# Separate completion semaphore for the last centred input chunk, and an earlier place for the per-group combine in the vector engine's mask loop

A Trainium2 kernel in raw Bass, reviewed for correctness before it was run.

## The reference

~~~python
import numpy as np
import jax
import jax.numpy as jnp
def _softmax(x, axis=-1):
    return jax.nn.softmax(x, axis=axis)
def _gelu(x):
    return jax.nn.gelu(x, approximate=True)
def _silu(x):
    return jax.nn.silu(x)
def _sigmoid(x):
    return jax.nn.sigmoid(x)
def _layernorm(x, axis=-1, eps=1e-05):
    m = jnp.mean(x, axis=axis, keepdims=True)
    v = jnp.var(x, axis=axis, keepdims=True)
    return (x - m) / jnp.sqrt(v + eps)
def _scatter_add(tgt, idx, src, axis=0):
    return tgt.at[idx].add(src)
def _segment_sum(src, seg, n):
    return jax.ops.segment_sum(src, seg, n)
kernel_name = 'mk_adj_preln_d1_adj_r2_0b76ef'
def setup_inputs(seed: int=0):
    np.random.seed(seed)
    _w = jnp.asarray
    def _rec_inputs():
        import jax
        import jax.numpy as jnp
        _gk = jax.random.key(seed)
        x = -0.0005207 + 1.001 * jax.random.normal(jax.random.fold_in(_gk, 1), (4096, 128), jnp.float32)
        _w = (1.0 + jnp.arange(4096, dtype=jnp.float32)) ** (-0.5)
        _w = _w / _w.mean()
        _pij = jnp.clip(0.00195312 * _w[:, None] * _w[None, :], 0.0, 1.0)
        _a = jax.random.uniform(jax.random.fold_in(_gk, 2), (4096, 4096)) < _pij
        adj = _a.astype(jnp.int32)
        return (x, adj)
    x, adj = _rec_inputs()
    def _L0_gnn_setup():
        import jax, jax.numpy as jnp
        import numpy as np
        N, IN_DIM, OUT_DIM = (4096, 128, 128)
        NEG_INF = -1000000000.0
        key = jax.random.key(seed)
        k1, k2, k3, k4 = jax.random.split(key, 4)
        X = jax.random.normal(k1, (N, IN_DIM), dtype=jnp.float32)
        A = jax.random.randint(k2, (N, N), 0, 2).astype(jnp.int32)
        W_fc = jax.random.normal(k3, (IN_DIM, OUT_DIM), dtype=jnp.float32) * (1.0 / np.sqrt(IN_DIM))
        b_fc = jnp.zeros((OUT_DIM,), dtype=jnp.float32)
        w_att = jax.random.normal(k4, (2 * OUT_DIM,), dtype=jnp.float32) * (1.0 / np.sqrt(2 * OUT_DIM))
        b_att = jnp.zeros((), dtype=jnp.float32)
        return {'X': X, 'A': A, 'W_fc': W_fc, 'b_fc': b_fc, 'w_att': w_att, 'b_att': b_att}
    _L0_gnn_all = _L0_gnn_setup()
    _L0_gnn_in = {k: v for k, v in _L0_gnn_all.items() if k in ('W_fc', 'b_fc', 'w_att', 'b_att')}
    del _L0_gnn_all
    return {'x': x, 'adj': adj, 'L0_gnn_W_fc': _L0_gnn_in['W_fc'], 'L0_gnn_b_fc': _L0_gnn_in['b_fc'], 'L0_gnn_w_att': _L0_gnn_in['w_att'], 'L0_gnn_b_att': _L0_gnn_in['b_att']}
def reference(x, adj, L0_gnn_W_fc, L0_gnn_b_fc, L0_gnn_w_att, L0_gnn_b_att):
    import jax
    import jax.numpy as jnp
    def _L0_gnn_ref(X, A, W_fc, b_fc, w_att, b_att):
        import jax, jax.numpy as jnp
        import numpy as np
        N, IN_DIM, OUT_DIM = (4096, 128, 128)
        NEG_INF = -1000000000.0
        H = X @ W_fc + b_fc
        d = H.shape[1]
        s_src = H @ w_att[:d]
        s_dst = H @ w_att[d:]
        scores = s_src[:, None] + s_dst[None, :] + b_att
        scores = jnp.where(A > 0, scores, jnp.float32(NEG_INF))
        alpha = jax.nn.softmax(scores, axis=1)
        return alpha @ H
    h = jnp.maximum(_layernorm(x, axis=-1), 0.0)
    x = x + _L0_gnn_ref(h, adj, L0_gnn_W_fc, L0_gnn_b_fc, L0_gnn_w_att, L0_gnn_b_att)
    return x
_drawn_inputs = setup_inputs
def setup_inputs(seed=0):
    import zlib
    import numpy as np
    out = dict(_drawn_inputs(seed))
    spreads = {'L0_gnn_b_fc': (0.0, 0.1)}
    factors = {}
    for name, (base, spread) in spreads.items():
        noise = np.random.default_rng([zlib.crc32(name.encode()), seed]).standard_normal(out[name].shape)
        drawn = base * np.exp(spread * noise) if base else spread * noise
        out[name] = jnp.asarray(drawn.astype(out[name].dtype))
    for name, factor in factors.items():
        out[name] = (out[name] * factor).astype(out[name].dtype)
    return out
~~~

## The kernel before

This version failed with a semaphore race:

~~~text
SemaphoreRace: DVE (I-636) increments semaphore 128:s_xc from 7 to 8 and is not ordered after PE (I-1175)'s wait for it >= 7, which can be met by Pool (I-241) (incremented it to 7) and also by this update: on hardware the wait may pass after either.
~~~

~~~python
from contextlib import ExitStack
import concourse.bass as bass
from concourse import mybir
P = 128
ALU = mybir.AluOpType
ACT = mybir.ActivationFunctionType
BF16 = mybir.dt.bfloat16
F32 = mybir.dt.float32
I32 = mybir.dt.int32
AX_X = mybir.AxisListType.X
RMAX = bass.bass_isa.ReduceOp.max
RADD = bass.bass_isa.ReduceOp.add
SUB = 4
NEG_INF = -1.0e9
EPS = 1.0e-5
MAX_SPREAD = 40.0
LOWEST_SCORE = -9.0e8
def gnn_kernel(nc, x, adj_t, adj, w_fc, w_fc_t, b_fc, w_att, a_att, b_att, out):
    N, D = x.shape
    T = N // P
    GROUPS, CHUNKS = adj_t.shape[0], adj_t.shape[1]
    Q = T // CHUNKS
    XP = T // Q
    UNITS = [(0, 1), (1, 2), (2, 4)] + [(t, t + Q) for t in range(Q, T, Q)]
    E = D + 2
    GC = 3 * D + 3
    assert D == P and GROUPS * SUB == T and XP == CHUNKS
    with ExitStack() as ctx:
        def sb(name, shape, dt):
            return ctx.enter_context(nc.sbuf_tensor(name, shape, dt))
        def sem(name):
            return ctx.enter_context(nc.semaphore(name))
        adj_int = sb("adj_int", [P, CHUNKS, SUB, Q * P], I32)
        mask = sb("mask", [P, CHUNKS, SUB, Q * P], BF16)
        G = sb("G", [P, T, GC + 1], BF16)
        xs = sb("xs", [P, T, D], F32)
        HS = sb("HS", [P, T, E], F32)
        xc = sb("xc", [P, 2, Q, D], F32)
        hT = sb("hT", [P, 2, Q, P], F32)
        rest = sb("rest", [P, 2, Q, D], F32)
        evac = sb("evac", [P, SUB, GC], F32)
        num = sb("num", [P, SUB, D], F32)
        w_ext = sb("w_ext", [P, E], F32)
        w_t = sb("w_t", [P, D], F32)
        a_sb = sb("a_sb", [P, 2], F32)
        b_row = sb("b_row", [P, D], F32)
        ident = sb("ident", [P, P], F32)
        neg1 = sb("neg1", [1, P], F32)
        sumH = sb("sumH", [P, D], F32)
        part = sb("part", [P, Q, D], F32)
        prod = sb("prod", [P, Q, D], F32)
        stats = sb("stats", [P, T, 6], F32)
        mean = sb("mean", [P, T], F32)
        dm = sb("dm", [P, T], F32)
        var = sb("var", [P, T], F32)
        rstd = sb("rstd", [P, T], F32)
        nhalf = sb("nhalf", [P, T], F32)
        rsq = sb("rsq", [P, T], F32)
        seed = sb("seed", [P, T], I32)
        d0 = sb("d0", [P, T], F32)
        wt = sb("wt", [P, T], F32)
        wrest = sb("wrest", [P, T], F32)
        wr = sb("wr", [P, T], F32)
        dmx = sb("dmx", [P, 1], F32)
        dtop = sb("dtop", [1, 1], F32)
        negD = sb("negD", [P, 1], F32)
        den = sb("den", [P, SUB], F32)
        emp = sb("emp", [P, SUB], F32)
        rden = sb("rden", [P, SUB], F32)
        sneg = sb("sneg", [P, 2], F32)
        snegr = sb("snegr", [P, 2], F32)
        a_row = sb("a_row", [P, 2, D], F32)
        ab = sb("ab", [P, 2, D], F32)
        ba = sb("ba", [P, 2], F32)
        batt = sb("batt", [P, 1], F32)
        s_full = sb("s_full", [P, T], F32)
        low = sb("low", [P, 2], F32)
        flag = sb("flag", [P, 1], I32)
        wide = adj_int[:].rearrange("p c s n -> p (c s n)").rearrange("p (b j) -> p b j", b=4)
        gen_adj = wide[:, 0, :]
        gen_d = wide[:, 1, :].bitcast(F32)
        gen_s = wide[:, 2, :].bitcast(F32)
        gen_p = wide[:, 3, :].bitcast(F32)
        gen_H = mask[:].rearrange("p c s n -> p (c s n)").bitcast(F32)[:, 0:T * D].rearrange("p (t d) -> p t d", t=T)
        d_full = sb("d_full", [P, T], F32)
        gen_x = sb("gen_x", [P, D], F32)
        gen_nmax = sb("gen_nmax", [P, 1], F32)
        gen_den = sb("gen_den", [P, 1], F32)
        gen_rden = sb("gen_rden", [P, 1], F32)
        d_line = nc.dram_tensor("d_line", [P, T], F32)
        bank = ctx.enter_context(nc.psum_tensor("bank", [P, 8, 512], F32))
        ps_T = [bank[:, i, :] for i in range(2)]
        ps_H = [bank[:, 2 + 2 * i:4 + 2 * i, 0:2 * E] for i in range(2)]
        ps_gen = bank[:, 2, 0:D]
        ps_wa = bank[:, 6, 0:2]
        ps_dmx = bank[0:1, 6, 128:256]
        ps_negD = bank[:, 7, 0:1]
        s_w = sem("s_w")
        s_b = sem("s_b")
        s_x = [sem(f"s_x{k}") for k in range(XP)]
        s_adj = [sem(f"s_adj{c}") for c in range(CHUNKS)]
        s_last = [sem(f"s_last{s}") for s in range(SUB)]
        s_id0 = sem("s_id0")
        s_id = sem("s_id")
        s_wa = sem("s_wa")
        s_wext = sem("s_wext")
        s_dve = sem("s_dve")
        s_stats = sem("s_stats")
        s_xc = sem("s_xc")
        s_T = sem("s_T")
        s_hT = sem("s_hT")
        s_H = sem("s_H")
        s_HS = sem("s_HS")
        s_dmx = sem("s_dmx")
        s_dmxT = sem("s_dmxT")
        s_dtop = sem("s_dtop")
        s_psD = sem("s_psD")
        s_negD = sem("s_negD")
        s_wt = sem("s_wt")
        s_wr = sem("s_wr")
        s_wparts = sem("s_wparts")
        s_g1 = sem("s_g1")
        s_rest = sem("s_rest")
        s_g2 = sem("s_g2")
        s_g3 = sem("s_g3")
        s_mask = sem("s_mask")
        s_chunk = sem("s_chunk")
        s_evac = sem("s_evac")
        s_comb = sem("s_comb")
        s_res = sem("s_res")
        s_mean = sem("s_mean")
        s_sumH = sem("s_sumH")
        s_pool = sem("s_pool")
        s_xb = sem("s_xb")
        s_out = sem("s_out")
        s_ab = sem("s_ab")
        s_sneg = sem("s_sneg")
        s_snegr = sem("s_snegr")
        s_flag = sem("s_flag")
        g_d = sem("g_d")
        g_dline = sem("g_dline")
        g_dB = sem("g_dB")
        g_row = sem("g_row")
        g_read = sem("g_read")
        g_dve = sem("g_dve")
        g_score = sem("g_score")
        g_prob = sem("g_prob")
        g_T = sem("g_T")
        g_pT = sem("g_pT")
        g_mm = sem("g_mm")
        g_res = sem("g_res")
        g_out = sem("g_out")
        x_v = x.rearrange("(p t) d -> p t d", p=P)
        out_v = out.rearrange("(p t) d -> p t d", p=P)
        adj_v = adj.rearrange("(p t) j -> p t j", p=P)
        block = ctx.enter_context(nc.Block())
        @block.sync
        def _(sp):
            for k in range(XP):
                sp.dma_start(xs[:, k * Q:(k + 1) * Q, :], x_v[:, k * Q:(k + 1) * Q, :]).then_inc(s_x[k], 16)
                if k == 0:
                    sp.dma_start(w_t[:], w_fc_t).then_inc(s_w, 16)
                    sp.dma_start(a_sb[:], a_att).then_inc(s_w, 16)
                    sp.dma_start(w_ext[:, 0:D], w_fc).then_inc(s_w, 16)
            sp.dma_start(b_row[:], b_fc.partition_broadcast(P)).then_inc(s_b, 16)
            sp.dma_start(a_row[:].rearrange("p c d -> p (c d)"), w_att.partition_broadcast(P)).then_inc(s_ab, 16)
            sp.dma_start(batt[:], b_att.partition_broadcast(P)).then_inc(s_ab, 16)
            for c in range(CHUNKS):
                sp.dma_start(adj_int[:, c], adj_t[0, c]).then_inc(s_adj[c], 16)
            with sp.Fori(1, GROUPS - 1) as g:
                for c in range(CHUNKS):
                    sp.wait_ge(s_mask, (g - 1) * CHUNKS + c + 1)
                    sp.dma_start(adj_int[:, c], adj_t[bass.ds(g, 1), c].rearrange("o p s n -> (o p) s n")).then_inc(s_adj[c], 16)
            for c in range(CHUNKS):
                sp.wait_ge(s_mask, (GROUPS - 2) * CHUNKS + c + 1)
                if c < CHUNKS - 1:
                    sp.dma_start(adj_int[:, c], adj_t[GROUPS - 1, c]).then_inc(s_adj[c], 16)
            for s in range(SUB):
                sp.dma_start(adj_int[:, CHUNKS - 1, s], adj_t[GROUPS - 1, CHUNKS - 1][:, s]).then_inc(s_last[s], 16)
            sp.wait_ge(s_flag, 1)
            general = sp.value_load(flag[0:1, 0:1], min_val=0, max_val=1)
            with sp.If(general != 0):
                sp.wait_ge(g_d, 1)
                sp.dma_start(d_line.ap(), d_full[:]).then_inc(g_dline, 16)
                sp.wait_ge(g_dline, 16)
                sp.dma_start(gen_d, d_line.ap().rearrange("p t -> (p t)").partition_broadcast(P)).then_inc(g_dB, 16)
                sp.wait_ge(s_out, 16 * (GROUPS - 1 + SUB))
                with sp.Fori(0, T) as s:
                    sp.wait_ge(g_read, s + 1)
                    sp.dma_start(gen_adj, adj_v[:, bass.ds(s, 1), :].rearrange("p o j -> p (o j)")).then_inc(g_row, 16)
                    sp.dma_start(gen_x[:], x_v[:, bass.ds(s, 1), :].rearrange("p o d -> p (o d)")).then_inc(g_row, 16)
                    sp.wait_ge(g_res, s + 1)
                    sp.dma_start(out_v[:, bass.ds(s, 1), :].rearrange("p o d -> p (o d)"), gen_x[:]).then_inc(g_out, 16)
                    sp.wait_ge(g_out, s * 16 + 16)
                    sp.sem_inc(g_read, 1)
            sp.end_ifs()
        @block.gpsimd
        def _(pool):
            nc.gpsimd.memset(neg1[:], -1.0)
            nc.gpsimd.memset(ident[:], 0.0).then_inc(s_id0, 1)
            pool.wait_ge(s_id0, 1)
            nc.gpsimd.affine_select(out=ident[:], in_=ident[:], compare_op=ALU.not_equal, fill=1.0, base=0,
                                    pattern=[[-1, P]], channel_multiplier=1).then_inc(s_id, 1)
            for k in range(XP - 1):
                pool.wait_ge(s_mean, k + 1)
                if k >= 2:
                    pool.wait_ge(s_T, k - 1)
                nc.gpsimd.tensor_tensor(xc[:, k % 2], xs[:, k * Q:(k + 1) * Q, :],
                                        mean[:, k * Q:(k + 1) * Q].unsqueeze(2).to_broadcast([P, Q, D]),
                                        ALU.subtract).then_inc(s_xc, 1)
            pool.wait_ge(s_wt, 1)
            nc.gpsimd.tensor_copy(G[:, :, 3 * D], wt[:]).then_inc(s_pool, 1)
            pool.wait_ge(s_pool, 1)
            nc.gpsimd.tensor_tensor(wrest[:], wt[:], G[:, :, 3 * D], ALU.subtract).then_inc(s_pool, 1)
            pool.wait_ge(s_pool, 2)
            nc.gpsimd.tensor_copy(G[:, :, 3 * D + 1], wrest[:]).then_inc(s_pool, 1)
            pool.wait_ge(s_pool, 3)
            nc.gpsimd.tensor_tensor(G[:, :, 3 * D + 2], wrest[:], G[:, :, 3 * D + 1],
                                    ALU.subtract).then_inc(s_wparts, 1)
            for u, (t0, t1) in enumerate(UNITS):
                pool.wait_ge(s_g2, u + 1)
                nc.gpsimd.tensor_tensor(G[:, t0:t1, 2 * D:3 * D], rest[:, u % 2, 0:t1 - t0],
                                        G[:, t0:t1, D:2 * D], ALU.subtract).then_inc(s_g3, 1)
            pool.wait_ge(s_sneg, 1)
            nc.gpsimd.partition_all_reduce(snegr[:], sneg[:], P, RMAX).then_inc(s_snegr, 1)
            step = 3
            pool.wait_ge(s_g3, len(UNITS))
            for k in range(XP):
                dst = part if k == 0 else prod
                nc.gpsimd.tensor_tensor(dst[:], HS[:, k * Q:(k + 1) * Q, 0:D],
                                        rstd[:, k * Q:(k + 1) * Q].unsqueeze(2).to_broadcast([P, Q, D]),
                                        ALU.mult).then_inc(s_pool, 1)
                step += 1
                pool.wait_ge(s_pool, step)
                if k > 0:
                    nc.gpsimd.tensor_tensor(part[:], part[:], prod[:], ALU.add).then_inc(s_pool, 1)
                    step += 1
                    pool.wait_ge(s_pool, step)
            half = Q // 2
            while half >= 1:
                nc.gpsimd.tensor_tensor(part[:, 0:half], part[:, 0:half], part[:, half:2 * half],
                                        ALU.add).then_inc(s_pool, 1)
                step += 1
                pool.wait_ge(s_pool, step)
                half //= 2
            nc.gpsimd.partition_all_reduce(sumH[:], part[:, 0, :], P, RADD).then_inc(s_sumH, 1)
            pool.wait_ge(s_b, 16)
            pool.wait_ge(s_xc, XP)
            for g in range(GROUPS):
                rows = xs[:, g * SUB:(g + 1) * SUB, :]
                nc.gpsimd.tensor_tensor(rows, rows, b_row[:].unsqueeze(1).to_broadcast([P, SUB, D]),
                                        ALU.add).then_inc(s_xb, 1)
        @block.scalar
        def _(act):
            for k in range(XP + 1):
                if k < XP:
                    act.wait_ge(s_T, k + 1)
                    if k >= 2:
                        act.wait_ge(s_H, k - 1)
                    nc.scalar.activation(hT[:, k % 2].rearrange("p q n -> p (q n)"), ps_T[k % 2], ACT.Relu).then_inc(s_hT, 1)
                if k >= 1:
                    act.wait_ge(s_H, k)
                    nc.scalar.copy(HS[:, (k - 1) * Q:k * Q, :].rearrange("p (b u) e -> p b (u e)", b=2),
                                   ps_H[(k - 1) % 2]).then_inc(s_HS, 1)
            act.wait_ge(s_negD, 1)
            nc.scalar.activation(wt[:], d0[:], ACT.Exp, bias=negD[:]).then_inc(s_wt, 1)
            act.wait_ge(s_wr, 1)
            for u in range(len(UNITS) + 1):
                if u < len(UNITS):
                    for t in range(*UNITS[u]):
                        last = nc.scalar.activation(G[:, t, 0:D], HS[:, t, 0:D], ACT.Copy, scale=wr[:, t:t + 1])
                    last.then_inc(s_g1, 1)
                if u >= 1:
                    t0, t1 = UNITS[u - 1]
                    act.wait_ge(s_rest, u)
                    nc.scalar.copy(G[:, t0:t1, D:2 * D], rest[:, (u - 1) % 2, 0:t1 - t0]).then_inc(s_g2, 1)
            def empty_banks(g, half, products_done):
                act.wait_ge(s_chunk, products_done)
                act.wait_ge(s_comb, g + 1)
                for s in range(SUB):
                    nc.scalar.copy(evac[:, s, :], bank[:, half * SUB + s, 0:GC]).then_inc(s_evac, 1)
                act.wait_ge(s_res, g + 1)
                rows = bass.ds(g * SUB, SUB)
                act.dma_start(out_v[:, rows, :], xs[:, rows, :]).then_inc(s_out, 16)
            with act.Fori(0, GROUPS // 2 - 1) as pair:
                for half in range(2):
                    empty_banks(pair * 2 + half, half, (pair * 2 + half + 1) * CHUNKS)
            empty_banks(GROUPS - 2, 0, (GROUPS - 1) * CHUNKS)
            act.wait_ge(s_comb, GROUPS)
            for s in range(SUB):
                act.wait_ge(s_chunk, GROUPS * CHUNKS - 1 + s + 1)
                nc.scalar.copy(evac[:, s, :], bank[:, SUB + s, 0:GC]).then_inc(s_evac, 1)
            for s in range(SUB):
                act.wait_ge(s_res, GROUPS - 1 + s + 1)
                row = (GROUPS - 1) * SUB + s
                act.dma_start(out_v[:, row, :], xs[:, row, :]).then_inc(s_out, 16)
            act.wait_ge(s_out, 16 * (GROUPS - 1 + SUB))
            act.wait_ge(s_flag, 1)
            general = act.value_load(flag[0:1, 0:1], min_val=0, max_val=1)
            with act.If(general != 0):
                with act.Fori(0, T) as s:
                    act.wait_ge(g_score, s + 1)
                    nc.scalar.activation(gen_p, gen_s, ACT.Exp, bias=gen_nmax[:],
                                         accum_out=gen_den[:]).then_inc(g_prob, 1)
                    for k in range(XP):
                        act.wait_ge(g_T, s * XP + k + 1)
                        if k >= 2:
                            act.wait_ge(g_mm, s * XP + k - 1)
                        nc.scalar.copy(hT[:, k % 2].rearrange("p q n -> p (q n)"), ps_T[k % 2]).then_inc(g_pT, 1)
            act.end_ifs()
        @block.vector
        def _(dve):
            chain = [0]
            def link(ins):
                chain[0] += 1
                ins.then_inc(s_dve, 1)
                dve.wait_ge(s_dve, chain[0])
            def means(k):
                dve.wait_ge(s_x[k], 16)
                for t in range(k * Q, (k + 1) * Q):
                    last = nc.vector.bn_stats(stats[:, t, :], xs[:, t, :])
                last.then_inc(s_stats, 1)
            def masks(g, c):
                dve.wait_ge(s_adj[c], (g + 1) * 16)
                return nc.vector.tensor_scalar(mask[:, c].rearrange("p s n -> p (s n)"),
                                               adj_int[:, c].rearrange("p s n -> p (s n)"), 0.0, None, ALU.is_gt)
            def rest_of(u):
                dve.wait_ge(s_g1, u + 1)
                if u >= 2:
                    dve.wait_ge(s_g3, u - 1)
                t0, t1 = UNITS[u]
                for t in range(t0, t1):
                    last = nc.vector.scalar_tensor_tensor(out=rest[:, u % 2, t - t0, :], in0=HS[:, t, 0:D],
                                                          scalar=wr[:, t:t + 1], in1=G[:, t, 0:D],
                                                          op0=ALU.mult, op1=ALU.subtract)
                last.then_inc(s_rest, 1)
            nc.vector.memset(den[:], 0.0).then_inc(s_comb, 1)
            nc.vector.memset(emp[:], 0.0).then_inc(s_evac, 1)
            dve.wait_ge(s_wa, 1)
            nc.vector.tensor_copy(w_ext[:, D:E], ps_wa).then_inc(s_wext, 1)
            means(0)
            for k in range(XP):
                if k + 1 < XP:
                    means(k + 1)
                tiles = slice(k * Q, (k + 1) * Q)
                dve.wait_ge(s_stats, k + 1)
                link(nc.vector.tensor_tensor(dm[:, tiles], stats[:, tiles, 4], stats[:, tiles, 1], ALU.subtract))
                nc.vector.scalar_tensor_tensor(out=mean[:, tiles], in0=dm[:, tiles], scalar=0.5,
                                               in1=stats[:, tiles, 1], op0=ALU.mult, op1=ALU.add).then_inc(s_mean, 1)
            dve.wait_ge(s_mean, XP)
            dve.wait_ge(s_T, XP - 2)
            for q in range(Q):
                t = (XP - 1) * Q + q
                last = nc.vector.tensor_scalar(xc[:, (XP - 1) % 2, q, :], xs[:, t, :], mean[:, t:t + 1], None,
                                               ALU.subtract)
            last.then_inc(s_xc, 1)
            link(nc.vector.tensor_tensor(var[:], stats[:, :, 2], stats[:, :, 5], ALU.add))
            link(nc.vector.scalar_tensor_tensor(out=dm[:], in0=dm[:], scalar=0.25, in1=dm[:],
                                                op0=ALU.mult, op1=ALU.mult))
            link(nc.vector.tensor_scalar(var[:], var[:], 1.0 / D, EPS, ALU.mult, ALU.add))
            link(nc.vector.tensor_tensor(var[:], var[:], dm[:], ALU.add))
            link(nc.vector.tensor_scalar(seed[:], var[:].bitcast(I32), 1, None, ALU.logical_shift_right))
            link(nc.vector.tensor_scalar(rstd[:].bitcast(I32), seed[:], -1.0, float(0x5F3759DF),
                                         ALU.mult, ALU.add))
            link(nc.vector.tensor_scalar(nhalf[:], var[:], -0.5, None, ALU.mult))
            for _ in range(3):
                link(nc.vector.tensor_tensor(rsq[:], rstd[:], rstd[:], ALU.mult))
                link(nc.vector.tensor_tensor(rsq[:], rsq[:], nhalf[:], ALU.mult))
                link(nc.vector.scalar_tensor_tensor(out=rstd[:], in0=rsq[:], scalar=1.5, in1=rstd[:],
                                                    op0=ALU.add, op1=ALU.mult))
            masks(0, 0).then_inc(s_mask, 1)
            dve.wait_ge(s_HS, XP)
            link(nc.vector.tensor_tensor(d0[:], HS[:, :, D + 1], rstd[:], ALU.mult))
            nc.vector.reduce_max(dmx[:], d0[:], AX_X).then_inc(s_dmx, 1)
            dve.wait_ge(s_dmxT, 1)
            nc.vector.reduce_max(dtop[:], ps_dmx, AX_X).then_inc(s_dtop, 1)
            dve.wait_ge(s_psD, 1)
            nc.vector.tensor_copy(negD[:], ps_negD).then_inc(s_negD, 1)
            masks(0, 1).then_inc(s_mask, 1)
            dve.wait_ge(s_wt, 1)
            nc.vector.tensor_tensor(wr[:], wt[:], rstd[:], ALU.mult).then_inc(s_wr, 1)
            dve.wait_ge(s_wr, 1)
            for u in range(len(UNITS)):
                rest_of(u)
                c = u - len(UNITS) + CHUNKS
                if c >= 2:
                    masks(0, c).then_inc(s_mask, 1)
            dve.wait_ge(s_ab, 32)
            dve.wait_ge(s_b, 16)
            for i in range(2):
                last = nc.vector.tensor_tensor(ab[:, i, :], a_row[:, i, :], b_row[:], ALU.mult)
            link(last)
            link(nc.vector.tensor_reduce(ba[:], ab[:], AX_X, ALU.add))
            link(nc.vector.tensor_tensor(s_full[:], HS[:, :, D], rstd[:], ALU.mult))
            link(nc.vector.tensor_scalar(s_full[:], s_full[:], ba[:, 0:1], None, ALU.add))
            nc.vector.tensor_reduce(sneg[:, 0:1], d0[:], AX_X, ALU.min, negate=True)
            nc.vector.tensor_reduce(sneg[:, 1:2], s_full[:], AX_X, ALU.min, negate=True).then_inc(s_sneg, 1)
            dve.wait_ge(s_snegr, 1)
            link(nc.vector.tensor_scalar(low[:, 0:1], snegr[:, 0:1], negD[:], MAX_SPREAD,
                                         ALU.subtract, ALU.is_le))
            link(nc.vector.tensor_tensor(low[:, 1:2], ba[:, 1:2], batt[:], ALU.add))
            link(nc.vector.tensor_scalar(low[:, 1:2], low[:, 1:2], snegr[:, 0:1], snegr[:, 1:2],
                                         ALU.subtract, ALU.subtract))
            link(nc.vector.scalar_tensor_tensor(out=low[:, 0:1], in0=low[:, 1:2], scalar=LOWEST_SCORE,
                                                in1=low[:, 0:1], op0=ALU.is_ge, op1=ALU.mult))
            nc.vector.tensor_scalar(flag[:], low[:, 0:1], 0.0, None, ALU.is_equal).then_inc(s_flag, 1)
            before_loop = chain[0]
            per_group = 5 + SUB
            def combine(g, base):
                def step(i, ins):
                    ins.then_inc(s_dve, 1)
                    dve.wait_ge(s_dve, base + i)
                dve.wait_ge(s_evac, (g + 1) * SUB + 1)
                step(1, nc.vector.tensor_tensor(num[:], evac[:, :, 0:D], evac[:, :, D:2 * D], ALU.add))
                step(2, nc.vector.tensor_tensor(num[:], num[:], evac[:, :, 2 * D:3 * D], ALU.add))
                nc.vector.tensor_reduce(den[:], evac[:, :, 3 * D:3 * D + 3], AX_X, ALU.add).then_inc(s_comb, 1)
                dve.wait_ge(s_comb, g + 2)
                step(3, nc.vector.tensor_scalar(emp[:], den[:], 0.0, None, ALU.is_equal))
                step(4, nc.vector.tensor_tensor(den[:], emp[:], den[:], ALU.add))
                step(5, nc.vector.reciprocal(rden[:], den[:]))
                dve.wait_ge(s_xb, g + 1)
                for s in range(SUB):
                    row = xs[:, bass.ds(g * SUB + s, 1), :].rearrange("p o d -> p (o d)")
                    ins = nc.vector.scalar_tensor_tensor(out=row, in0=num[:, s, :], scalar=rden[:, s:s + 1],
                                                         in1=row, op0=ALU.mult, op1=ALU.add)
                    ins.then_inc(s_dve, 1)
                dve.wait_ge(s_dve, base + 5 + SUB)
                for s in range(SUB):
                    row = xs[:, bass.ds(g * SUB + s, 1), :].rearrange("p o d -> p (o d)")
                    ins = nc.vector.scalar_tensor_tensor(out=row, in0=sumH[:], scalar=emp[:, s:s + 1],
                                                         in1=row, op0=ALU.mult, op1=ALU.add)
                ins.then_inc(s_res, 1)
            def combine_bank(s, base):
                def step(i, ins):
                    ins.then_inc(s_dve, 1)
                dve.wait_ge(s_evac, (GROUPS - 1) * SUB + s + 2)
                row = xs[:, (GROUPS - 1) * SUB + s, :]
                col = slice(s, s + 1)
                step(1, nc.vector.tensor_reduce(den[:, col], evac[:, s, 3 * D:3 * D + 3], AX_X, ALU.add))
                step(2, nc.vector.tensor_tensor(num[:, s, :], evac[:, s, 0:D], evac[:, s, D:2 * D], ALU.add))
                dve.wait_ge(s_dve, base + 1)
                step(3, nc.vector.tensor_scalar(emp[:, col], den[:, col], 0.0, None, ALU.is_equal))
                dve.wait_ge(s_dve, base + 2)
                step(4, nc.vector.tensor_tensor(num[:, s, :], num[:, s, :], evac[:, s, 2 * D:3 * D], ALU.add))
                dve.wait_ge(s_dve, base + 3)
                step(5, nc.vector.tensor_tensor(den[:, col], emp[:, col], den[:, col], ALU.add))
                step(6, nc.vector.scalar_tensor_tensor(out=row, in0=sumH[:], scalar=emp[:, col], in1=row,
                                                       op0=ALU.mult, op1=ALU.add))
                dve.wait_ge(s_dve, base + 5)
                step(7, nc.vector.reciprocal(rden[:, col], den[:, col]))
                dve.wait_ge(s_dve, base + 7)
                nc.vector.scalar_tensor_tensor(out=row, in0=num[:, s, :], scalar=rden[:, col], in1=row,
                                               op0=ALU.mult, op1=ALU.add).then_inc(s_res, 1)
            dve.wait_ge(s_sumH, 1)
            nc.vector.tensor_scalar(sumH[:], sumH[:], 1.0 / N, None, ALU.mult).then_inc(s_dve, 1)
            dve.wait_ge(s_dve, before_loop + 1)
            before_loop += 1
            with dve.Fori(1, GROUPS - 1) as g:
                for c in range(CHUNKS):
                    dve.wait_ge(s_chunk, (g - 1) * CHUNKS + c + 1)
                    masks(g, c).then_inc(s_mask, 1)
                    if c == CHUNKS - 2:
                        combine(g - 1, before_loop + (g - 1) * per_group)
            for c in range(CHUNKS - 1):
                dve.wait_ge(s_chunk, (GROUPS - 2) * CHUNKS + c + 1)
                masks(GROUPS - 1, c).then_inc(s_mask, 1)
            combine(GROUPS - 2, before_loop + (GROUPS - 2) * per_group)
            for s in range(SUB):
                dve.wait_ge(s_last[s], 16)
                nc.vector.tensor_scalar(mask[:, CHUNKS - 1, s], adj_int[:, CHUNKS - 1, s], 0.0, None,
                                        ALU.is_gt).then_inc(s_mask, 1)
            for s in range(SUB):
                combine_bank(s, before_loop + (GROUPS - 1) * per_group + s * 7)
            dve.wait_ge(s_flag, 1)
            general = dve.value_load(flag[0:1, 0:1], min_val=0, max_val=1)
            with dve.If(general != 0):
                dve.wait_ge(s_res, GROUPS - 1 + SUB)
                nc.vector.tensor_scalar(d_full[:], d0[:], ba[:, 1:2], None, ALU.add).then_inc(g_d, 1)
                for t in range(T):
                    last = nc.vector.scalar_tensor_tensor(out=gen_H[:, t, :], in0=HS[:, t, 0:D],
                                                          scalar=rstd[:, t:t + 1], in1=b_row[:],
                                                          op0=ALU.mult, op1=ALU.add)
                last.then_inc(g_read, 1)
                dve.wait_ge(g_read, 1)
                dve.wait_ge(g_dB, 16)
                with dve.Fori(0, T) as s:
                    dve.wait_ge(g_row, s * 32 + 32)
                    nc.vector.tensor_scalar(gen_s, gen_d, s_full[:, bass.ds(s, 1)], batt[:],
                                            ALU.add, ALU.add).then_inc(g_dve, 1)
                    dve.wait_ge(g_dve, s * 5 + 1)
                    nc.vector.scalar_tensor_tensor(out=gen_p, in0=gen_adj, scalar=0.0, in1=gen_s,
                                                   op0=ALU.is_gt, op1=ALU.mult).then_inc(g_dve, 1)
                    dve.wait_ge(g_dve, s * 5 + 2)
                    nc.vector.tensor_scalar(gen_s, gen_adj, 0.0, 1.0, ALU.is_gt, ALU.subtract).then_inc(g_dve, 1)
                    dve.wait_ge(g_dve, s * 5 + 3)
                    nc.vector.scalar_tensor_tensor(out=gen_s, in0=gen_s, scalar=-NEG_INF, in1=gen_p,
                                                   op0=ALU.mult, op1=ALU.add).then_inc(g_dve, 1)
                    dve.wait_ge(g_dve, s * 5 + 4)
                    nc.vector.tensor_reduce(gen_nmax[:], gen_s, AX_X, ALU.max, negate=True).then_inc(g_score, 1)
                    dve.wait_ge(g_prob, s + 1)
                    nc.vector.reciprocal(gen_rden[:], gen_den[:]).then_inc(g_dve, 1)
                    dve.wait_ge(g_dve, s * 5 + 5)
                    dve.wait_ge(g_mm, s * XP + XP)
                    nc.vector.scalar_tensor_tensor(out=gen_x[:], in0=ps_gen, scalar=gen_rden[:], in1=gen_x[:],
                                                   op0=ALU.mult, op1=ALU.add).then_inc(g_res, 1)
            dve.end_ifs()
        @block.tensor
        def _(pe):
            pe.wait_ge(s_w, 48)
            nc.tensor.matmul(ps_wa, w_t[:], a_sb[:], start=True, stop=True).then_inc(s_wa, 1)
            pe.wait_ge(s_id, 1)
            pe.wait_ge(s_wext, 1)
            for k in range(XP + 1):
                if k < XP:
                    pe.wait_ge(s_xc, k + 1)
                    if k >= 2:
                        pe.wait_ge(s_hT, k - 1)
                    for q in range(Q):
                        last = nc.tensor.transpose(ps_T[k % 2][:, q * P:(q + 1) * P], xc[:, k % 2, q, :], ident[:])
                    last.then_inc(s_T, 1)
                if k >= 1:
                    j = k - 1
                    pe.wait_ge(s_hT, j + 1)
                    if j >= 2:
                        pe.wait_ge(s_HS, j - 1)
                    for q in range(Q):
                        last = nc.tensor.matmul(ps_H[j % 2][:, q // 2, (q % 2) * E:(q % 2 + 1) * E],
                                                hT[:, j % 2, q, :], w_ext[:], start=True, stop=True)
                    last.then_inc(s_H, 1)
            pe.wait_ge(s_dmx, 1)
            nc.tensor.transpose(ps_dmx, dmx[:], ident[:]).then_inc(s_dmxT, 1)
            pe.wait_ge(s_dtop, 1)
            nc.tensor.matmul(ps_negD, neg1[:], dtop[:], start=True, stop=True).then_inc(s_psD, 1)
            pe.wait_ge(s_wparts, 1)
            def products(g, half, c):
                pe.wait_ge(s_mask, g * CHUNKS + c + 1)
                for q in range(Q):
                    t = c * Q + q
                    if t in [t0 for t0, _ in UNITS]:
                        pe.wait_ge(s_g3, [t0 for t0, _ in UNITS].index(t) + 1)
                    for s in range(SUB):
                        last = nc.tensor.matmul(bank[:, half * SUB + s, 0:GC], mask[:, c, s, q * P:(q + 1) * P],
                                                G[:, t, 0:GC], start=(t == 0), stop=(t == T - 1))
                last.then_inc(s_chunk, 1)
            with pe.Fori(0, GROUPS // 2 - 1) as pair:
                for c in range(CHUNKS):
                    products(pair * 2, 0, c)
                pe.wait_ge(s_evac, pair * (2 * SUB) + 1)
                for c in range(CHUNKS):
                    products(pair * 2 + 1, 1, c)
                pe.wait_ge(s_evac, pair * (2 * SUB) + SUB + 1)
            for c in range(CHUNKS):
                products(GROUPS - 2, 0, c)
            pe.wait_ge(s_evac, (GROUPS - 2) * SUB + 1)
            for c in range(CHUNKS - 1):
                products(GROUPS - 1, 1, c)
            for s in range(SUB):
                pe.wait_ge(s_mask, GROUPS * CHUNKS - 1 + s + 1)
                for q in range(Q):
                    t = (CHUNKS - 1) * Q + q
                    last = nc.tensor.matmul(bank[:, SUB + s, 0:GC], mask[:, CHUNKS - 1, s, q * P:(q + 1) * P],
                                            G[:, t, 0:GC], start=False, stop=(t == T - 1))
                last.then_inc(s_chunk, 1)
            pe.wait_ge(s_flag, 1)
            general = pe.value_load(flag[0:1, 0:1], min_val=0, max_val=1)
            with pe.If(general != 0):
                with pe.Fori(0, T) as s:
                    pe.wait_ge(g_prob, s + 1)
                    pe.wait_ge(g_read, s + 1)
                    prob = gen_p.rearrange("m (p t) -> m t p", t=T)
                    for k in range(XP + 1):
                        if k < XP:
                            pe.wait_ge(g_pT, s * XP + k - 1) if k >= 2 else None
                            for q in range(Q):
                                last = nc.tensor.transpose(ps_T[k % 2][:, q * P:(q + 1) * P],
                                                           prob[:, k * Q + q, :], ident[:])
                            last.then_inc(g_T, 1)
                        if k >= 1:
                            j = k - 1
                            pe.wait_ge(g_pT, s * XP + j + 1)
                            for q in range(Q):
                                last = nc.tensor.matmul(ps_gen, hT[:, j % 2, q, :], gen_H[:, j * Q + q, :],
                                                        start=(j == 0 and q == 0), stop=(j == XP - 1 and q == Q - 1))
                            last.then_inc(g_mm, 1)
            pe.end_ifs()
def kernel(x, adj, L0_gnn_W_fc, L0_gnn_b_fc, L0_gnn_w_att, L0_gnn_b_att):
    import numpy as np
    import concourse.bacc as bacc
    from concourse.bass_utils import run_bass_kernel_spmd
    x, adj = np.asarray(x), np.asarray(adj)
    w, b = np.asarray(L0_gnn_W_fc), np.asarray(L0_gnn_b_fc)
    a, b_att = np.asarray(L0_gnn_w_att), np.asarray(L0_gnn_b_att)
    n, d = x.shape
    tiles = n // P
    chunks = 8
    adj_t = np.ascontiguousarray(
        adj.reshape(P, tiles // SUB, SUB, P, chunks, tiles // chunks).transpose(1, 4, 3, 2, 5, 0)
    ).reshape(tiles // SUB, chunks, P, SUB, tiles // chunks * P)
    arrays = {
        "x": x, "adj_t": adj_t, "adj": adj, "w_fc": w, "w_fc_t": np.ascontiguousarray(w.T), "b_fc": b,
        "w_att": a, "a_att": np.ascontiguousarray(a.reshape(2, d).T), "b_att": b_att.reshape(1),
    }
    nc = bacc.Bacc("TRN2", target_bir_lowering=False, num_devices=1)
    ins = [nc.dram_tensor(k, v.shape, mybir.dt.from_np(v.dtype), kind="ExternalInput").ap() for k, v in arrays.items()]
    out = nc.dram_tensor("out", x.shape, mybir.dt.from_np(x.dtype), kind="ExternalOutput").ap()
    gnn_kernel(nc, *ins, out)
    return run_bass_kernel_spmd(nc, [arrays], core_ids=[0]).results[0]["out"]
~~~

## The change

The last centred chunk of `xc` is produced by the Vector engine while the first seven come from GpSimd, so the two producers get separate semaphores and the tensor engine waits on whichever one matches the chunk. The combine of the previous group moves from the seventh mask chunk to the fourth, in the loop and in the unrolled last group. Half of the next group's masks are then ready while the combine waits for its evacuation, and the other half are built afterwards while the tensor engine works through the first half.

~~~diff
--- before.py
+++ after.py
@@ -106,8 +106,9 @@
         s_wext = sem("s_wext")
         s_dve = sem("s_dve")
         s_stats = sem("s_stats")
         s_xc = sem("s_xc")
+        s_xc_last = sem("s_xc_last")
         s_T = sem("s_T")
         s_hT = sem("s_hT")
         s_H = sem("s_H")
         s_HS = sem("s_HS")
@@ -244,9 +245,10 @@
                 pool.wait_ge(s_pool, step)
                 half //= 2
             nc.gpsimd.partition_all_reduce(sumH[:], part[:, 0, :], P, RADD).then_inc(s_sumH, 1)
             pool.wait_ge(s_b, 16)
-            pool.wait_ge(s_xc, XP)
+            pool.wait_ge(s_xc, XP - 1)
+            pool.wait_ge(s_xc_last, 1)
             for g in range(GROUPS):
                 rows = xs[:, g * SUB:(g + 1) * SUB, :]
                 nc.gpsimd.tensor_tensor(rows, rows, b_row[:].unsqueeze(1).to_broadcast([P, SUB, D]),
                                         ALU.add).then_inc(s_xb, 1)
@@ -352,9 +354,9 @@
             for q in range(Q):
                 t = (XP - 1) * Q + q
                 last = nc.vector.tensor_scalar(xc[:, (XP - 1) % 2, q, :], xs[:, t, :], mean[:, t:t + 1], None,
                                                ALU.subtract)
-            last.then_inc(s_xc, 1)
+            last.then_inc(s_xc_last, 1)
             link(nc.vector.tensor_tensor(var[:], stats[:, :, 2], stats[:, :, 5], ALU.add))
             link(nc.vector.scalar_tensor_tensor(out=dm[:], in0=dm[:], scalar=0.25, in1=dm[:],
                                                 op0=ALU.mult, op1=ALU.mult))
             link(nc.vector.tensor_scalar(var[:], var[:], 1.0 / D, EPS, ALU.mult, ALU.add))
@@ -458,14 +460,15 @@
             with dve.Fori(1, GROUPS - 1) as g:
                 for c in range(CHUNKS):
                     dve.wait_ge(s_chunk, (g - 1) * CHUNKS + c + 1)
                     masks(g, c).then_inc(s_mask, 1)
-                    if c == CHUNKS - 2:
+                    if c == CHUNKS // 2 - 1:
                         combine(g - 1, before_loop + (g - 1) * per_group)
             for c in range(CHUNKS - 1):
                 dve.wait_ge(s_chunk, (GROUPS - 2) * CHUNKS + c + 1)
                 masks(GROUPS - 1, c).then_inc(s_mask, 1)
-            combine(GROUPS - 2, before_loop + (GROUPS - 2) * per_group)
+                if c == CHUNKS // 2 - 1:
+                    combine(GROUPS - 2, before_loop + (GROUPS - 2) * per_group)
             for s in range(SUB):
                 dve.wait_ge(s_last[s], 16)
                 nc.vector.tensor_scalar(mask[:, CHUNKS - 1, s], adj_int[:, CHUNKS - 1, s], 0.0, None,
                                         ALU.is_gt).then_inc(s_mask, 1)
@@ -511,9 +514,12 @@
             pe.wait_ge(s_id, 1)
             pe.wait_ge(s_wext, 1)
             for k in range(XP + 1):
                 if k < XP:
-                    pe.wait_ge(s_xc, k + 1)
+                    if k < XP - 1:
+                        pe.wait_ge(s_xc, k + 1)
+                    else:
+                        pe.wait_ge(s_xc_last, 1)
                     if k >= 2:
                         pe.wait_ge(s_hT, k - 1)
                     for q in range(Q):
                         last = nc.tensor.transpose(ps_T[k % 2][:, q * P:(q + 1) * P], xc[:, k % 2, q, :], ident[:])
~~~

## The check

The check is the build for the chip, then a run in the instruction-level simulator with its race detector on. The run must end, and the outputs must be finite and agree with the reference within bounds. The ways it can end:

A. it passes
B. a data race: two accesses to the same memory (SBUF, PSUM or DRAM) that nothing orders, a PSUM bank conflict among them
C. a semaphore race: a wait that different increments can meet, or an increment or clear that is not ordered with a wait and can change what the wait sees
D. deadlock or hang: instructions wait on each other for ever, whether the build finds the cycle, the simulator stops, or the run times out
E. NaN or inf turns up in an output or on the way
F. wrong values: finite, but they differ from the reference by more than the check allows
G. a read of memory that was never written or still holds another tile's data, or an access out of bounds
H. the build refuses the kernel: no space, an operand or instruction that the hardware rules do not allow, or a check of the builder such as low-precision accumulation
I. the chip stops the program with an error

## The review, before the run

Sizes: T=32, GROUPS=8, CHUNKS=XP=8, Q=4, SUB=4, and UNITS has 10 entries.

**`s_xc` and `s_xc_last`.** GpSimd alone now raises `s_xc`, from 0 to 7. PE waits for k+1 with k=0..6, then for `s_xc_last` >= 1. The last chunk goes into `xc` slot 1, last used by k=5. `dve.wait_ge(s_T, XP - 2)` waits for 6, so the k=5 transposes have finished. GpSimd waits for `s_xc` >= 7 and `s_xc_last` >= 1 before overwriting `xs`, which covers every centring read. The reported semaphore race is closed.

**Moved combine, liveness.** At g, c=3, the Vector engine waits for `s_evac` >= 4g+1. ACT needs `s_chunk` >= 8g for that, so PE must finish chunks 4..7 of group g-1. Their masks were built one trip earlier, so PE does not need the waiting engine. ACT also needs `s_comb` >= g, which the memset or combine(g-2) supplies. The unrolled group behaves the same way: combine(6) waits for `s_evac` >= 29, which needs `s_chunk` >= 56. There is no cycle.

**Moved combine, reuse.**
- The four last-chunk masks overwrite `mask[:, 7]`, which group 6 read. combine(6) still precedes them, and its evacuation wait implies `s_chunk` >= 56.
- `evac` is rewritten only after `act.wait_ge(s_comb, g + 1)`, which follows all of the previous combine's reads of it.
- `emp` and `num` are safe across groups because ACT waits for `s_res` before the next evacuation.

**Counts.**
- `s_mask` ends at 56+7+4=67, and PE's last wait is 67.
- `s_chunk` ends at 63+4=67, and ACT's last wait is 67.
- `s_comb` reaches 8, which ACT waits for before the last group.
- `s_dve` rises by 9 per combine and 7 per `combine_bank`, matching the bases.
- `s_adj[c]` reaches 128 for c<7; chunk 7 of the last group uses `s_last`.

**`s_evac` with two producers.** The Vector engine's memset takes it to 1, then ACT raises it. PE's first wait is for 1. ACT's first increment needs `s_chunk` >= 8, hence masks that the Vector engine issues after that memset. The two increments are therefore ordered, and ACT's cannot stand in for the memset's.

**PSUM.** Banks 0..3 and 4..7 alternate, with each reuse behind an `s_evac` wait. In the tail, ACT reads bank 4+s only after that bank's own `s_chunk` increment. The setup uses of the banks are drained through `s_hT`, `s_dmx`, `s_dtop` and `s_wparts`.

**`xs` and `s_xb`, the least trusted place.** GpSimd adds the bias in place, `nc.gpsimd.tensor_tensor(rows, rows, b_row...)`, once per group, taking `s_xb` to 8. The only consumer wait is `dve.wait_ge(s_xb, g + 1)` inside `combine`. That function now runs for g=0..6, so the largest value waited for is 7.

Group 7 goes through `combine_bank`, which waits only for `s_evac` and `s_dve`. It reads and writes `row = xs[:, (GROUPS - 1) * SUB + s, :]`, rows 28..31. Those are exactly the rows of GpSimd's eighth add.

No indirect path closes this. The eighth add is GpSimd's last instruction, and nothing waits for its increment to 8. `s_sumH` is raised before the adds. ACT and PE never wait on `s_xb`. The Trainium skill's big-picture architecture page says engines run in parallel and synchronise only through semaphores, so the two accesses are unordered.

In simulated time the add finishes long before the tail, so the values would probably be right. A detector that judges by ordering should still report it. The earlier message tied a wait for 7 to the increment that reached 7, so a wait for 7 should not be credited with the eighth add. The earlier failure came at the start of the run and could have hidden this one. The diff leaves it untouched.

**Numerics.** Row sums, the empty-row mean and the bias are unchanged. Moving the combine alters no arithmetic. The fallback branch should not be taken for these inputs.

Chances: A 23%, B 64%, C 6%, D 2%, E 1%, F 2%, G 1%, H 1%, I 0%.

Forecast: B

## The result

The version failed with a data race.

~~~text
RaceCondition: Single-core race (core 0)
READ(xs) without proper synchronization with prior op WRITE(xs) which is Pool instruction #60, but this READ is only synchronized with Pool instructions through #59.
Prior Instruction I-318 :  PL TensorTensor out=[dt.float32@xs_set+3584:[[4096, 128], [1, 512]]] in=[dt.float32@xs_set+3584:[[4096, 128], [1, 512]], dt.float32@b_row_set:[[128, 128], [0, 4], [1, 128]]] op=AluOpType.add  update:S[s_xb]++1
Current Instruction I-962 : DVE TensorScalarPtr out=[dt.float32@xs_set+3584:[[4096, 128], [1, 128]]] in=[dt.float32@sumH_set:[[128, 128], [1, 128]], dt.float32@emp_set:[[4, 128], [1, 1]], dt.float32@xs_set+3584:[[4096, 128], [1, 128]]] op0=AluOpType.mult reverse0=False op1=AluOpType.add reverse1=False apply_transpose=False is_tensor_scalar_addr=False is_scalar_tensor_tensor=True is_tensor_tensor_scan=False negate_second_output=False  update:S[s_dve]++1
~~~

## The repair

A later version passed the same check. Against the failing version:

~~~diff
--- before.py
+++ after.py
@@ -472,6 +472,7 @@
                 dve.wait_ge(s_last[s], 16)
                 nc.vector.tensor_scalar(mask[:, CHUNKS - 1, s], adj_int[:, CHUNKS - 1, s], 0.0, None,
                                         ALU.is_gt).then_inc(s_mask, 1)
+            dve.wait_ge(s_xb, GROUPS)
             for s in range(SUB):
                 combine_bank(s, before_loop + (GROUPS - 1) * per_group + s * 7)
             dve.wait_ge(s_flag, 1)
~~~

## Why

The fault is a missing wait on `s_xb` before the tail of the last group.

GpSimd adds the bias to `xs` in place, once per group: `nc.gpsimd.tensor_tensor(rows, rows, b_row[:]...).then_inc(s_xb, 1)` over `range(GROUPS)`. With GROUPS = 8, `s_xb` ends at 8. Group 7 covers rows 28 to 31, which begin at element 7 × 4 × 128 = 3584 of a partition and span 512 elements. That is the output `xs_set+3584` with `[1, 512]` in the message, so the prior write is the eighth add.

The only wait on `s_xb` in the failing version is `dve.wait_ge(s_xb, g + 1)` inside `combine`. `combine` runs for g = 0 to 5 from the loop (`combine(g - 1, ...)` for g = 1 to 6) and for g = 6 from `combine(GROUPS - 2, ...)`. The largest value waited for is therefore 7, which the seventh add supplies. That fits the message, in which the read is synchronised with Pool through #59 while the write is #60.

Group 7 goes through `combine_bank`, whose waits name only `s_evac` and `s_dve`. Its step 6 reads `row = xs[:, (GROUPS - 1) * SUB + s, :]` with `in0=sumH[:]` and `scalar=emp[:, col]`. For s = 0 that is element 3584, 128 elements long, with `emp` at offset 0. These are the operands of the current instruction in the message. Rows 29 to 31 lie under the same unordered add. The message names only the first conflict.

No other engine supplies the order. The eighth add is GpSimd's last instruction. ACT and PE never wait on `s_xb`, and `s_sumH` is raised before any of the eight adds.

The repair is one line, `dve.wait_ge(s_xb, GROUPS)`, before the `combine_bank` loop. Only GpSimd increments `s_xb`, in program order, so the value 8 can come only from the eighth add. The wait stands ahead of all four calls on the Vector engine, so it covers rows 28 to 31, reads and writes alike.

It is a cure and not a silencing: it adds the missing dependency and changes no data path. It adds no cycle either. Before its adds GpSimd waits only for `s_b`, `s_xc` and `s_xc_last` and for work finished in the setup. The last-chunk masks are issued before the new wait, so PE is not held behind it. The repaired version passed.

The lines of the change under review did not cause this. The old kernel had the same `combine_bank` with the same waits, and its `combine` calls also stopped at g = 6. Moving the combine to `c == CHUNKS // 2 - 1` alters when the wait for 7 is made, not its value.

The `s_xc_last` lines removed the earlier semaphore race: this run reports a different fault, and the repaired version keeps those lines and passes. The old kernel would presumably have shown this data race once past the semaphore race, but that was not run.

The evidence does not show when the eighth add actually finished relative to the read. The message speaks of ordering only, so whether the failing version's output values were right is not known.

## On a chip

The ordering is missing on a chip too: the Trainium skill's page on the big picture of the architecture says that engines run in parallel and that unsynchronised access to the same memory is a real hazard. If GpSimd were late, rows 28 to 31 could lose the bias or the combined result. Nothing shown says that it would be late, since its add is issued early and the read comes in the tail, so harm is possible but not demonstrated.

## The review in hindsight

The review was right in letter, place and mechanism. The step that decided it was to compare the increments with the largest wait: "taking `s_xb` to 8" against "the largest value waited for is 7", and then to list the waits of `combine_bank` and match its rows 28..31 to GpSimd's eighth add. It also looked for an indirect path through `s_sumH`, ACT and PE before settling.

Two flaws are small. "That function now runs for g=0..6" reads as if the change had brought this about, although the old kernel called `combine` for the same groups; the review corrects this later with "The diff leaves it untouched". And "In simulated time the add finishes long before the tail" was stated without working out any times. The forecast did not rest on it.

## What to carry to other kernels

When the last trip of a loop is peeled into its own function, list every wait of the loop body and check that the peeled copy makes each one, with its final value, or orders the same accesses by another wait, as `combine_bank` does with `s_dve` in place of `s_comb`. For each semaphore, set the total of increments beside the largest value that any consumer waits for; here 8 against 7 left one in-place add unordered. When a change fixes one reported fault, read the rest of the kernel again, because the first report can hide an older fault that the change does not touch.
